# A change to a kernel

A Trainium2 kernel in raw Bass. Each change is traced through the code before it is run; then its result is given, and at the end why.

## The inputs

From the reference program:

~~~python
kernel_name = 'mk_xattn_ffn_d1_seqx_r4_78f309'
~~~

The reference program's inputs, by name, type and shape:

~~~text
x: float32 [8, 256, 256]
ctx_1024: float32 [8, 256, 256]
L0_xattn_Wq: float32 [256, 256]
L0_xattn_bq: float32 [256]
L0_xattn_Wk: float32 [256, 256]
L0_xattn_bk: float32 [256]
L0_xattn_Wv: float32 [256, 256]
L0_xattn_bv: float32 [256]
L0_xattn_Wo: float32 [256, 256]
L0_xattn_bo: float32 [256]
L0_ffn_moe_router: float32 [256, 8]
L0_ffn_moe_w13: float32 [8, 256, 1024]
L0_ffn_moe_w2: float32 [8, 512, 256]
~~~

## The kernel

This version passes the check below. Parts that the changes do not touch are left out, as marked.

~~~python
from contextlib import ExitStack
import concourse.bass as bass
from concourse import mybir
F32 = mybir.dt.float32
F32R = mybir.dt.float32r
BF16 = mybir.dt.bfloat16
I32 = mybir.dt.int32
U32 = mybir.dt.uint32
ALU = mybir.AluOpType
ACT = mybir.ActivationFunctionType
AX_X = mybir.AxisListType.X
P = 128
EPS = 1e-5
TOP = 2
def at_least(engine, semaphore, count):
    if not (isinstance(count, int) and count <= 0):
        engine.wait_ge(semaphore, count)
def own(engine, semaphore):
    engine.wait_ge(semaphore, 1)
def xattn_moe(nc, x, ctx_in, wq, bq, wk, bk, wv, bv, wo, bo, router, w13, w2, out):
    B, S, D = x.shape
    NE, _, F2 = w13.shape
    F = F2 // 2
    T = B * S
    KD = D // P
    KF = F // P
    NS = S // P
    NBLK = (TOP * T + NE * (P - 1)) // P
    NMETA = NBLK + 1
    ROWS = NE * T
    SCALE = float(D) ** -0.5
    assert KD == 2 and NS == 2 and S == 256 and F == 512 and out.shape[0] == T + P
    xn_dram = nc.dram_tensor("xn_dram", (T + P, D), F32).ap()
    table = nc.dram_tensor("token_table", (ROWS + P, 2), I32).ap()
    with ExitStack() as ctx:
        def sb(name, shape, dt=F32):
            return ctx.enter_context(nc.sbuf_tensor(name, shape, dt))
        def bank(name):
            return ctx.enter_context(nc.psum_tensor(name, [P, 512], F32))
        def sem(name):
            return ctx.enter_context(nc.semaphore(name))
        w13_hi = sb("w13_hi", [P, NE * KD * F2], F32R)
        w13_lo = sb("w13_lo", [P, NE * KD * F2], F32R)
        w13_raw = sb("w13_raw", [P, F2])
# ... lines 45 to 47 left out
        before = sb("before", [P, P], BF16)
        ones_b = sb("ones_b", [P, P], BF16)
        expert_no = sb("expert_no", [P, NS, TOP, NE])
        expert_row = sb("expert_row", [P, NS, NE])
# ... lines 52 to 54 left out
        bT = sb("bT", [P, KD, D])
# ... lines 56 to 64 left out
        c_val = sb("c_val", [P, NS, D])
        xn = sb("xn", [P, NS, D])
        xnT = sb("xnT", [P, KD, S])
        cT = sb("cT", [P, KD, S])
        qT = sb("qT", [P, KD, S])
        probs = sb("probs", [P, NS, S])
        pT = sb("pT", [P, NS, S])
        zT = sb("zT", [P, KD, S])
        x1 = sb("x1", [P, NS, D])
# ... lines 74 to 76 left out
        spare = x_res[:, 1, :].bitcast(I32).rearrange("p (c w) -> p c w", w=2)
        wq_sb, wk_sb, wv_sb, wo_sb, woT = probs, pT, zT, x1, xn2
        bq_wide, bv_wide = (x2T[:, n, :].rearrange("p (k c) -> p k c", k=KD) for n in range(2))
        st = sb("st", [P, 2, NS, 6])
# ... lines 81 to 91 left out
        top_i = sb("top_i", [P, NS, 8], U32)
        top_f = sb("top_f", [P, NS, TOP])
        onehot = sb("onehot", [P, NS, TOP, NE])
        member = sb("member", [P, NS, NE], BF16)
        so_far = sb("so_far", [P, NE], BF16)
        pos = sb("pos", [P, NS, NE])
        picked = sb("picked", [P, NS, TOP, NE])
        slot_f = sb("slot_f", [P, NS, TOP])
        slot = sb("slot", [P, NS, TOP], I32)
        gap = sb("gap", [P, NS])
        egap = sb("egap", [P, NS])
        egap1 = sb("egap1", [P, NS])
        entry = sb("entry", [P, NS, TOP, 2], I32)
        entry_f = entry[:].bitcast(F32)
        cnt = sb("cnt", [P, NE])
        over = xn[:, 0, 0:NE * (T // P)].rearrange("p (e n) -> p e n", e=NE)
# ... lines 108 to 116 left out
        tab_g = sb("tab_g", [P, 2, 2], I32)
        tab_s = sb("tab_s", [P, 2, 2], I32)
        xgT_hi = sb("xgT_hi", [P, KD, P], F32R)
        xgT_lo = sb("xgT_lo", [P, KD, P], F32R)
        xg, y = c_turn, x_ln
        sg, h = (z[:].rearrange("p k d -> p (k d)") for z in (xnT, probs))
        hT = zT[:].rearrange("p k (j c) -> p (k j) c", c=P)
        banks = [bank(f"bank{n}") for n in range(8)]
        X, C, Q, SC, PT, Z, O, M = banks
        G, U, XG, HT, Y = banks[:5]
        s_wq, s_wk, s_wv, s_wo, s_small = (sem(f"s_{n}") for n in ("wq", "wk", "wv", "wo", "small"))
        s_xl, s_xs, s_raw, s_hi, s_lo = (sem(f"s_{n}") for n in ("xl", "xs", "raw", "hi", "lo"))
        s_w2 = sem("s_w2")
        s_zeroed, s_filled = sem("s_zeroed"), sem("s_filled")
        s_const, s_pre, s_wide, s_spare = (sem(f"s_{n}") for n in ("const", "pre", "wide", "spare"))
        s_fold, s_folded = sem("s_fold"), sem("s_folded")
        s_xn, s_xnT, s_XT, s_CT, s_cT, s_cturn, s_cval = (
            sem(f"s_{n}") for n in ("xn", "xnT", "XT", "CT", "cT", "cturn", "cval"))
        s_Q, s_qT, s_QB, s_qbk, s_S, s_max, s_nb, s_exp, s_rinv = (
            sem(f"s_{n}") for n in ("Q", "qT", "QB", "qbk", "S", "max", "nb", "exp", "rinv"))
        s_PT, s_pT, s_Z, s_zT, s_O, s_x1, s_xb = (
            sem(f"s_{n}") for n in ("PT", "pT", "Z", "zT", "O", "x1", "xb"))
        s_st1, s_ve1, s_rs1, s_st2, s_ve2, s_rs2, s_xn2, s_X2, s_x2T = (
            sem(f"s_{n}") for n in ("st1", "ve1", "rs1", "st2", "ve2", "rs2", "xn2", "X2", "x2T"))
        s_bn1, s_bn2 = sem("s_bn1"), sem("s_bn2")
        s_store_x1, s_store_xn = sem("s_store_x1"), sem("s_store_xn")
        s_L, s_log, s_topv, s_topi, s_topf, s_gap, s_egap, s_eg1, s_hot, s_mem, s_acc = (
            sem(f"s_{n}") for n in ("L", "log", "topv", "topi", "topf", "gap", "egap", "eg1", "hot", "mem", "acc"))
        s_POS, s_pos, s_pick, s_slotf, s_slot, s_w0, s_w1, s_tok, s_scat = (
            sem(f"s_{n}") for n in ("POS", "pos", "pick", "slotf", "slot", "w0", "w1", "tok", "scat"))
        s_CNT, s_m, s_meta = sem("s_CNT"), sem("s_m"), sem("s_meta")
        s_tabg = [sem(f"s_tabg{n}") for n in range(2)]
        s_tabs = [sem(f"s_tabs{n}") for n in range(2)]
        s_gath = [sem(f"s_gath{n}") for n in range(2)]
        s_XG, s_xgh, s_xgl, s_G, s_U, s_silu, s_h, s_HT, s_hT, s_Y, s_y, s_add = (
            sem(f"s_{n}") for n in ("XG", "xgh", "xgl", "G", "U", "silu", "h", "HT", "hT", "Y", "y", "add"))
        x_v = x.rearrange("b (s p) d -> b p s d", p=P)
        c_v = ctx_in.rearrange("b (s p) d -> b p s d", p=P)
        w13_v = w13.rearrange("e (k p) f -> (e k) p f", p=P)
        w2_v = w2.rearrange("e (k p) d -> e p k d", p=P)
        rows_v = out[0:T].rearrange("(b s p) d -> b p s d", p=P, s=NS)
        xn_v = xn_dram[0:T].rearrange("(b s p) d -> b p s d", p=P, s=NS)
        def part(i):
            if not isinstance(i, int):
                return True, True, True, True
            return -1 <= i < B - 1, 0 <= i < B, 1 <= i <= B, 2 <= i <= B + 1
        def batches(engine, step):
            for i in range(-1, 3):
                step(i)
            with engine.Fori(3, B - 2) as i:
                step(i)
            for i in range(B - 2, B + 2):
                step(i)
        LAST_SPLIT = B + 1 + 3
        BEHIND = range(LAST_SPLIT + 1, NE * KD)
        def blocks(engine, step):
            for b in range(3):
                step(0, b)
            with engine.Fori(1, (NBLK - 3) // 2) as j:
                step(j, 1)
                step(j, 2)
            for b in range(NBLK - 2, NBLK + 1):
                step(0, b)
        assert NBLK % 2 == 1
        block = ctx.enter_context(nc.Block())
        @block.sync
        def _(sp):
            def kp(w):
                return w.rearrange("(k p) d -> p k d", p=P)
            def norm_operand(b):
                at_least(sp, s_xn, b)
                sp.dma_start(x_ln[:], x_v[b]).then_inc(s_xl, 16)
            def turn_operand(b):
                at_least(sp, s_CT, b)
                sp.dma_start(c_turn[:], c_v[b]).then_inc(s_cturn, 16)
            def raw(n):
                at_least(sp, s_lo, n)
                sp.dma_start(w13_raw[:], w13_v[n]).then_inc(s_raw, 16)
            sp.dma_start(wq_sb[:], kp(wq)).then_inc(s_wq, 16)
            sp.dma_start(wk_sb[:], kp(wk)).then_inc(s_wk, 16)
            norm_operand(0)
            turn_operand(0)
            with nc.allow_non_contiguous_dma("three bias vectors turned into columns"):
                for n, b in enumerate((bq, bk, bv)):
                    sp.dma_start(bias_col[:, n, :], b.rearrange("(k p) -> p k", p=P)).then_inc(s_small, 16)
            sp.dma_start(bo_row[0:1, :], bo.rearrange("(a d) -> a d", a=1)).then_inc(s_small, 16)
            sp.dma_start(wo_sb[:], kp(wo)).then_inc(s_wo, 16)
            sp.dma_start(wv_sb[:], kp(wv)).then_inc(s_wv, 16)
            sp.dma_start(router_sb[:], kp(router)).then_inc(s_small, 16)
            raw(0)
            norm_operand(1)
            sp.wait_ge(s_pre, 1)
# ... lines 209 to 215 left out
            turn_operand(1)
            raw(1)
            raw(2)
            def step(i):
                nxt, cur, prev, prev2 = part(i)
                p = i - 1
                more = not isinstance(i, int) or i < B - 2
                if more and cur:
                    norm_operand(i + 2)
                if cur:
                    at_least(sp, s_Z, i)
                    sp.dma_start(c_val[:], c_v[i]).then_inc(s_cval, 16)
                if more and cur:
                    turn_operand(i + 2)
                if not isinstance(i, int) or i >= 0:
                    raw(i + 3)
                if cur:
                    sp.dma_start(w2_sb[:, bass.ds(i * (KF * D), KF * D)].rearrange("p (k d) -> p k d", k=KF),
                                 w2_v[i]).then_inc(s_w2, 16)
                if prev:
                    sp.wait_ge(s_x1, p + 1)
                    sp.dma_start(rows_v[p], x1[:]).then_inc(s_store_x1, 16)
                if cur:
                    if isinstance(i, int) and i == 0:
                        sp.wait_ge(s_zeroed, 32)
                        sp.wait_ge(s_filled, 32)
                    at_least(sp, s_x1, i)
                    sp.dma_start(x_res[:], x_v[i]).then_inc(s_xs, 16)
                if prev:
                    sp.wait_ge(s_xn2, p + 1)
                    sp.dma_start(xn_v[p], xn2[:]).then_inc(s_store_xn, 16)
            batches(sp, step)
            for n in BEHIND:
                raw(n)
            def first_row(j, c):
                return sp.value_load(meta[0:1, 1, bass.ds(2 * j + c, 1)], min_val=0, max_val=ROWS)
            def rows_gather(j, c):
                r = first_row(j, c)
                sp.dma_start(tab_g[:, c % 2, :], table[bass.ds(r, P), :]).then_inc(s_tabg[c % 2], 16)
            def rows_scatter(j, c):
                r = first_row(j, c)
                sp.dma_start(tab_s[:, c % 2, :], table[bass.ds(r, P), :]).then_inc(s_tabs[c % 2], 16)
            sp.wait_ge(s_meta, 1)
            sp.wait_ge(s_scat, 16 * B * NS * TOP)
            rows_gather(0, 0)
            rows_gather(0, 1)
            def load_rows(j, c):
                b = 2 * j + c
                if not isinstance(b, int) or b + 2 < NBLK:
                    sp.wait_ge(s_gath[c % 2], 16 * (j + c // 2 + 1))
                    rows_gather(j, c + 2)
                if not isinstance(b, int) or b < NBLK:
                    at_least(sp, s_add, 16 * (b - 1))
                    rows_scatter(j, c)
            blocks(sp, load_rows)
            sp.wait_ge(s_add, 16 * NBLK)
            sp.wait_ge(s_store_x1, 16 * B)
            sp.wait_ge(s_zeroed, 32)
        @block.scalar
        def _(act):
            def folded(count, dst, src):
                act.wait_ge(s_fold, count)
                nc.scalar.activation(dst, src, ACT.Copy).then_inc(s_folded, 1)
            def high(n):
                act.wait_ge(s_raw, 16 * (n + 1))
                nc.scalar.activation(w13_hi[:, bass.ds(n * F2, F2)], w13_raw[:], ACT.Copy).then_inc(s_hi, 1)
            high(0)
            folded(1, bT[:].rearrange("p k d -> p (k d)"), Z[:])
            def step(i):
                nxt, cur, prev, prev2 = part(i)
                n, p, pp = i + 1, i - 1, i - 2
                if nxt:
                    act.wait_ge(s_XT, n + 1)
                    nc.scalar.activation(xnT[:].rearrange("p k d -> p (k d)"), X[:], ACT.Copy).then_inc(s_xnT, 1)
                if cur:
                    act.wait_ge(s_nb, i + 1)
                    at_least(act, s_rinv, i)
                    for s in range(NS):
                        nc.scalar.activation(probs[:, s, :], SC[:, s * S:(s + 1) * S], ACT.Exp,
                                             bias=nbias[:, s:s + 1], scale=SCALE,
                                             accum_out=rowsum[:, s:s + 1]).then_inc(s_exp, 1)
                if nxt:
                    act.wait_ge(s_CT, n + 1)
                    nc.scalar.activation(cT[:].rearrange("p k d -> p (k d)"), C[:], ACT.Copy).then_inc(s_cT, 1)
                if isinstance(i, int) and i == 0:
                    high(2)
                if isinstance(i, int) and i == -1:
                    folded(2, small[:], M[:, 0:2 * KD + 1])
                    folded(3, woT[:].rearrange("p k d -> p (k d)"), PT[:])
                    high(1)
                if prev2:
                    act.wait_ge(s_gap, pp + 1)
                    nc.scalar.activation(egap[:], gap[:], ACT.Exp).then_inc(s_egap, 1)
                if cur:
                    act.wait_ge(s_PT, i + 1)
                    at_least(act, s_Z, i)
                    nc.scalar.activation(pT[:].rearrange("p k d -> p (k d)"), PT[:], ACT.Copy).then_inc(s_pT, 1)
                if isinstance(i, int) and i == 0:
                    folded(5, bvo[:], O[:, 0:D])
                if nxt:
                    act.wait_ge(s_Q, n + 1)
                    for m in range(KD):
                        nc.scalar.activation(qT[:, m, :], Q[:, m * S:(m + 1) * S], ACT.Identity,
                                             bias=small[:, m:m + 1]).then_inc(s_qT, 1)
                if isinstance(i, int) and i == -1:
                    folded(4, mvo[:].rearrange("p k d -> p (k d)"), SC[:])
                if not isinstance(i, int) or i >= 0:
                    high(i + 3)
                if cur:
                    act.wait_ge(s_Z, i + 1)
                    nc.scalar.activation(zT[:].rearrange("p k d -> p (k d)"), Z[:], ACT.Copy).then_inc(s_zT, 1)
                if prev:
                    act.wait_ge(s_X2, p + 1)
                    nc.scalar.activation(x2T[:].rearrange("p k d -> p (k d)"), X[:], ACT.Copy).then_inc(s_x2T, 1)
            batches(act, step)
            for n in BEHIND:
                high(n)
            def expert(j, c):
                b = 2 * j + c
                cur = not isinstance(b, int) or b < NBLK
                nxt = not isinstance(b, int) or b + 1 < NBLK
                if cur:
                    act.wait_ge(s_G, b + 1)
                    at_least(act, s_h, b)
                    nc.scalar.activation(sg, G[:], ACT.Silu).then_inc(s_silu, 1)
                if nxt:
                    act.wait_ge(s_XG, b + 2)
                    nc.scalar.activation(xgT_hi[:].rearrange("p k d -> p (k d)"), XG[:, 0:D], ACT.Copy).then_inc(s_xgh, 1)
                if not isinstance(b, int) or b >= 1:
                    act.wait_ge(s_Y, b)
                    act.wait_ge(s_tabs[(c + 1) % 2], 16 * (j + (c - 1) // 2 + 1))
                    at_least(act, s_add, 16 * (b - 2))
                    q = (c + 1) % 2
                    nc.scalar.activation(y[:, q, :], Y[:, 0:D], ACT.Copy,
                                         scale=tab_s[:, q, 1:2].bitcast(F32)).then_inc(s_y, 1)
            act.wait_ge(s_XG, 1)
            nc.scalar.activation(xgT_hi[:].rearrange("p k d -> p (k d)"), XG[:, 0:D], ACT.Copy).then_inc(s_xgh, 1)
            blocks(act, expert)
        @block.gpsimd
        def _(pool):
# ... lines 356 to 365 left out
            kw = dict(channel_multiplier=0, allow_small_or_imprecise_dtypes=True)
            g.iota(expert_no[:], [[0, NS], [0, TOP], [1, NE]], base=0, **kw).then_inc(s_const, 1)
            g.iota(expert_row[:], [[0, NS], [T, NE]], base=0, **kw).then_inc(s_const, 1)
            g.iota(block_edge[:], [[0, NE], [P, T // P]], base=0, **kw).then_inc(s_const, 1)
            g.iota(block_no[:], [[1, NMETA], [0, NE]], base=0, **kw).then_inc(s_const, 1)
            g.iota(entry[:, :, :, 0], [[P, NS], [0, TOP]], base=-S, channel_multiplier=1).then_inc(s_tok, 1)
            def rstd_of(which, s_in, s_eps, s_out, count):
                pool.wait_ge(s_in, count)
                g.tensor_scalar(var_eps[:, which, :], mv[:, which, :, 1], EPS, None, ALU.add).then_inc(s_eps, 1)
                pool.wait_ge(s_eps, count)
                g.tensor_tensor(rstd[:, which, :], var_eps[:, which, :], minus_half[:], ALU.pow).then_inc(s_out, 1)
            pool.wait_ge(s_pre, 2)
            rstd_of(0, s_st1, s_ve1, s_rs1, 1)
            def step(i):
                nxt, cur, prev, prev2 = part(i)
                n, p, pp = i + 1, i - 1, i - 2
                more = not isinstance(i, int) or i < B - 2
                if more:
                    rstd_of(0, s_st1, s_ve1, s_rs1, i + 3)
                if prev:
                    rstd_of(1, s_st2, s_ve2, s_rs2, p + 1)
                if cur:
                    pool.wait_ge(s_xs, 16 * (i + 1))
                    if isinstance(i, int):
                        pool.wait_ge(s_folded, 5)
                    for s in range(NS):
                        g.tensor_tensor(x_res[:, s, :], x_res[:, s, :], bvo[:], ALU.add).then_inc(s_xb, 1)
                if isinstance(i, int) and i == 1:
                    pool.wait_ge(s_filled, 32)
                if prev2:
                    pool.wait_ge(s_tok, 2 * pp + 2)
                    pool.wait_ge(s_slot, pp + 1)
                    pool.wait_ge(s_w1, pp + 1)
                    own(pool, s_const)
                    for s in range(NS):
                        for k in range(TOP):
                            g.indirect_dma_start(
                                out=table[:, :], out_offset=bass.IndirectOffsetOnAxis(ap=slot[:, s, k:k + 1], axis=0),
                                in_=entry[:, s, k, :], in_offset=None).then_inc(s_scat, 16)
            batches(pool, step)
            def gather(j, c):
                q = c % 2
                pool.wait_ge(s_tabg[q], 16 * (j + c // 2 + 1))
                own(pool, s_const)
                g.indirect_dma_start(
                    out=xg[:, q, :], out_offset=None, in_=xn_dram[:, :],
                    in_offset=bass.IndirectOffsetOnAxis(ap=tab_g[:, q, 0:1], axis=0)).then_inc(s_gath[q], 16)
            pool.wait_ge(s_store_xn, 16 * B)
            pool.wait_ge(s_store_x1, 16 * B)
# ... lines 415 to 417 left out
            def expert(j, c):
                b = 2 * j + c
                if not isinstance(b, int) or b + 2 < NBLK:
                    pool.wait_ge(s_XG, b + 1)
                    gather(j, c + 2)
                if not isinstance(b, int) or b >= 1:
                    q = (c + 1) % 2
                    pool.wait_ge(s_y, b)
                    at_least(pool, s_add, 16 * (b - 1))
                    own(pool, s_const)
                    g.indirect_dma_start(
                        out=out[:, :], out_offset=bass.IndirectOffsetOnAxis(ap=tab_s[:, q, 0:1], axis=0),
                        in_=y[:, q, :], in_offset=None, compute_op=ALU.add).then_inc(s_add, 16)
            blocks(pool, expert)
        @block.vector
        def _(dve):
# ... lines 434 to 436 left out
            v.memset(ones_b[:], 1.0).then_inc(s_wide, 1)
            v.memset(so_far[:], 0.0).then_inc(s_acc, 1)
            v.memset(minus_half[:], -0.5).then_inc(s_pre, 1)
            def norm_stats(which, src, s_bn, s_out, count):
                for s in range(NS):
                    v.bn_stats(st[:, which, s, :], src(s)).then_inc(s_bn, 1)
                for s in range(NS):
                    dve.wait_ge(s_bn, NS * (count - 1) + s + 1)
                    own(dve, s_pre)
                    w = v.bn_aggr(mv[:, which, s, :], st[:, which, s, :])
                w.then_inc(s_out, 1)
            def norm_in_stats(b):
                dve.wait_ge(s_xl, 16 * (b + 1))
                at_least(dve, s_xn, b)
                norm_stats(0, lambda s: x_ln[:, s, :], s_bn1, s_st1, b + 1)
            def norm_in(b):
                dve.wait_ge(s_rs1, b + 1)
                at_least(dve, s_XT, b)
                for s in range(NS):
                    w = v.tensor_scalar(xn[:, s, :], x_ln[:, s, :], mv[:, 0, s, 0:1], rstd[:, 0, s:s + 1],
                                        ALU.subtract, ALU.mult)
                w.then_inc(s_xn, 1)
            norm_in_stats(0)
            norm_in(0)
            dve.wait_ge(s_small, 80)
            dve.wait_ge(s_wide, 2)
            for k in range(KD):
                v.tensor_scalar(bq_wide[:, k, :], ones_f[:], bias_col[:, 0, k:k + 1], None, ALU.mult).then_inc(s_wide, 1)
                v.tensor_scalar(bv_wide[:, k, :], ones_f[:], bias_col[:, 2, k:k + 1], None, ALU.mult).then_inc(s_wide, 1)
            def low(n):
                dve.wait_ge(s_hi, n + 1)
                at = bass.ds(n * F2, F2)
                v.tensor_tensor(w13_lo[:, at], w13_raw[:], w13_hi[:, at].bitcast(F32), ALU.subtract).then_inc(s_lo, 1)
            low(0)
            def step(i):
                nxt, cur, prev, prev2 = part(i)
                n, p, pp = i + 1, i - 1, i - 2
                more = not isinstance(i, int) or i < B - 2
                if cur:
                    dve.wait_ge(s_S, i + 1)
                    at_least(dve, s_nb, i)
                    v.tensor_reduce(smax[:], SC[:].rearrange("p (s k) -> p s k", s=NS), AX_X, ALU.max).then_inc(s_max, 1)
                    dve.wait_ge(s_max, 2 * i + 1)
                    dve.wait_ge(s_qbk, i + 1)
                    v.scalar_tensor_tensor(out=full_max[:], in0=smax[:], scalar=SCALE, in1=qbk[:],
                                           op0=ALU.mult, op1=ALU.add).then_inc(s_max, 1)
                    dve.wait_ge(s_max, 2 * i + 2)
                    at_least(dve, s_exp, NS * i)
                    v.tensor_tensor(nbias[:], qbk[:], full_max[:], ALU.subtract).then_inc(s_nb, 1)
                if more:
                    norm_in_stats(i + 2)
                if isinstance(i, int) and i == 0:
                    low(2)
                if prev2:
                    dve.wait_ge(s_L, pp + 1)
                    at_least(dve, s_topi, NS * pp)
# ... lines 493 to 497 left out
                    for s in range(NS):
                        dve.wait_ge(s_topv, NS * pp + s + 1)
                        own(dve, s_pre)
                        v.max_index(top_i[:, s, :], top_v[:, s, :], logits[:, s, :]).then_inc(s_topi, 1)
                    v.tensor_tensor(gap[:], top_v[:, :, 1], top_v[:, :, 0], ALU.subtract).then_inc(s_gap, 1)
                    dve.wait_ge(s_topi, NS * pp + NS)
                    v.tensor_copy(top_f[:], top_i[:, :, 0:TOP]).then_inc(s_topf, 1)
                    dve.wait_ge(s_topf, pp + 1)
                    v.tensor_tensor(onehot[:], expert_no[:], top_f[:].unsqueeze(3).to_broadcast([P, NS, TOP, NE]),
                                    ALU.is_equal).then_inc(s_hot, 1)
                    dve.wait_ge(s_hot, pp + 1)
                    at_least(dve, s_acc, NS * pp + 1)
                    v.tensor_tensor(member[:], onehot[:, :, 0, :], onehot[:, :, 1, :], ALU.add).then_inc(s_mem, 1)
                if prev:
                    dve.wait_ge(s_O, p + 1)
# ... lines 513 to 516 left out
                    for s in range(NS):
                        w = v.scalar_tensor_tensor(out=x1[:, s, :], in0=O[:, s * D:(s + 1) * D], scalar=rinv[:, s:s + 1],
                                                   in1=x_res[:, s, :], op0=ALU.mult, op1=ALU.add)
                    w.then_inc(s_x1, 1)
                if nxt:
                    dve.wait_ge(s_QB, n + 1)
                    dve.wait_ge(s_folded, 2)
                    at_least(dve, s_nb, n)
                    v.tensor_scalar(qbk[:], M[:, 32:32 + NS], small[:, 2 * KD:2 * KD + 1], SCALE,
                                    ALU.add, ALU.mult).then_inc(s_qbk, 1)
                if prev:
                    dve.wait_ge(s_x1, p + 1)
                    norm_stats(1, lambda s: x1[:, s, :], s_bn2, s_st2, p + 1)
                if more:
                    norm_in(i + 2)
                if cur:
                    dve.wait_ge(s_exp, NS * (i + 1))
                    at_least(dve, s_x1, i)
                    v.reciprocal(rinv[:], rowsum[:]).then_inc(s_rinv, 1)
                if prev:
                    dve.wait_ge(s_rs2, p + 1)
                    at_least(dve, s_store_xn, 16 * p)
                    for s in range(NS):
                        w = v.tensor_scalar(xn2[:, s, :], x1[:, s, :], mv[:, 1, s, 0:1], rstd[:, 1, s:s + 1],
                                            ALU.subtract, ALU.mult)
                    w.then_inc(s_xn2, 1)
                if prev2:
                    dve.wait_ge(s_POS, pp + 1)
                    v.tensor_tensor(pos[:].rearrange("p s e -> p (s e)"), M[:, 64:64 + NS * NE],
                                    expert_row[:].rearrange("p s e -> p (s e)"), ALU.add).then_inc(s_pos, 1)
                    dve.wait_ge(s_acc, NS * pp + 1)
                    for s in range(NS):
                        v.tensor_tensor(so_far[:], so_far[:], member[:, s, :], ALU.add).then_inc(s_acc, 1)
                        dve.wait_ge(s_acc, NS * pp + s + 2)
                    dve.wait_ge(s_pos, pp + 1)
                    for k in range(TOP):
                        w = v.tensor_tensor(picked[:, :, k, :], onehot[:, :, k, :], pos[:], ALU.mult)
                    w.then_inc(s_pick, 1)
                    dve.wait_ge(s_egap, pp + 1)
                    v.tensor_scalar(egap1[:], egap[:], 1.0, None, ALU.add).then_inc(s_eg1, 1)
                    dve.wait_ge(s_pick, pp + 1)
                    v.tensor_reduce(slot_f[:], picked[:], AX_X, ALU.add).then_inc(s_slotf, 1)
                    at_least(dve, s_scat, 16 * NS * TOP * pp)
                    dve.wait_ge(s_tok, 2 * pp + 1)
                    v.tensor_scalar(entry[:, :, :, 0], entry[:, :, :, 0], float(S), None, ALU.add).then_inc(s_tok, 2)
                    dve.wait_ge(s_slotf, pp + 1)
                    v.tensor_copy(slot[:], slot_f[:]).then_inc(s_slot, 1)
                    dve.wait_ge(s_eg1, pp + 1)
                    v.reciprocal(entry_f[:, :, 0, 1], egap1[:]).then_inc(s_w0, 1)
                    dve.wait_ge(s_w0, pp + 1)
                    v.tensor_tensor(entry_f[:, :, 1, 1], egap[:], entry_f[:, :, 0, 1], ALU.mult).then_inc(s_w1, 1)
                if isinstance(i, int) and i == -1:
                    low(1)
                if not isinstance(i, int) or i >= 0:
                    low(i + 3)
            batches(dve, step)
            def link(ins, n):
                ins.then_inc(s_m, 1)
                dve.wait_ge(s_m, n)
            dve.wait_ge(s_CNT, 1)
            link(v.tensor_copy(cnt[:], M[:, 0:NE]), 1)
            link(v.tensor_tensor(over, cnt[:].unsqueeze(2).to_broadcast([P, NE, T // P]), block_edge[:], ALU.is_gt), 2)
            link(v.tensor_reduce(nblk[:], over, AX_X, ALU.add), 3)
            link(v.tensor_tensor_scan(ends[:], ones_f[:, 0:NE], nblk[:], 0.0, ALU.mult, ALU.add), 4)
            link(v.tensor_tensor(done, block_no[:], ends[:].unsqueeze(1).to_broadcast([P, NMETA, NE]), ALU.is_ge), 5)
            link(v.tensor_tensor(done_n, done, nblk[:].unsqueeze(1).to_broadcast([P, NMETA, NE]), ALU.mult), 6)
            link(v.tensor_reduce(blk_e[:], done, AX_X, ALU.add), 7)
            link(v.tensor_reduce(blk_s[:], done_n, AX_X, ALU.add), 8)
            link(v.tensor_tensor(blk_j[:], block_no[:, :, 0], blk_s[:], ALU.subtract), 9)
            link(v.tensor_scalar(blk_j[:], blk_j[:], float(P), None, ALU.mult), 10)
            link(v.scalar_tensor_tensor(out=blk_r[:], in0=blk_e[:], scalar=float(T), in1=blk_j[:],
                                        op0=ALU.mult, op1=ALU.add), 11)
            link(v.tensor_scalar(meta[:, 0, :], blk_e[:], float(NE - 1), None, ALU.min), 12)
            v.tensor_scalar(meta[:, 1, :], blk_r[:], float(ROWS), None, ALU.min).then_inc(s_meta, 1)
            for n in BEHIND:
                low(n)
            def tokens_low(b):
                dve.wait_ge(s_xgh, b + 1)
                v.tensor_tensor(xgT_lo[:].rearrange("p k d -> p (k d)"), XG[:, 0:D],
                                xgT_hi[:].rearrange("p k d -> p (k d)").bitcast(F32), ALU.subtract).then_inc(s_xgl, 1)
            tokens_low(0)
            def expert(j, c):
                b = 2 * j + c
                if not isinstance(b, int) or b < NBLK:
                    dve.wait_ge(s_silu, b + 1)
                    dve.wait_ge(s_U, b + 1)
                    at_least(dve, s_HT, b)
                    v.tensor_tensor(h, sg, U[:], ALU.mult).then_inc(s_h, 1)
                    if not isinstance(b, int) or b + 1 < NBLK:
                        tokens_low(b + 1)
                    dve.wait_ge(s_HT, b + 1)
                    v.tensor_copy(zT[:].rearrange("p k d -> p (k d)"), HT[:]).then_inc(s_hT, 1)
            blocks(dve, expert)
        @block.tensor
        def _(pe):
            t = nc.tensor
            def turned(dst, src, cols):
                for s in range(src.shape[1]):
                    for k in range(cols):
                        w = t.transpose(dst[:, k * src.shape[1] * P + s * P:k * src.shape[1] * P + (s + 1) * P],
                                        src[:, s, k * P:(k + 1) * P], ident[:])
                return w
            def fold_biases():
                pe.wait_ge(s_small, 80)
                pe.wait_ge(s_wide, 6)
                for n, wt in ((0, wk_sb), (1, wq_sb)):
                    for m in range(KD):
                        for k in range(KD):
                            t.matmul(M[:, n * KD + m:n * KD + m + 1], wt[:, k, m * P:(m + 1) * P],
                                     bias_col[:, n, k:k + 1], start=(k == 0), stop=(k == KD - 1))
                for k in range(KD):
                    w = t.matmul(M[:, 2 * KD:2 * KD + 1], bq_wide[:, k, :], bias_col[:, 1, k:k + 1],
                                 start=(k == 0), stop=(k == KD - 1))
                w.then_inc(s_fold, 1)
            def turn_wo():
                pe.wait_ge(s_const, 4)
                pe.wait_ge(s_wo, 16)
                turned(PT, wo_sb, KD).then_inc(s_fold, 1)
            def fold_values():
                pe.wait_ge(s_wv, 16)
                pe.wait_ge(s_folded, 3)
                for m in range(KD):
                    for k in range(KD):
                        w = t.matmul(SC[:, m * D:(m + 1) * D], wv_sb[:, k, m * P:(m + 1) * P], woT[:, k, :],
                                     start=(k == 0), stop=(k == KD - 1))
                w.then_inc(s_fold, 1)
            def fold_value_bias():
                for k in range(KD):
                    t.matmul(O[:, 0:D], bv_wide[:, k, :], woT[:, k, :], start=(k == 0), stop=False)
                t.matmul(O[:, 0:D], ones_f[0:1, :], bo_row[0:1, :], start=False, stop=True).then_inc(s_fold, 1)
# ... lines 647 to 654 left out
            def step(i):
# ... lines 656 to 699 left out
                def project(m):
                    for k in range(KD):
                        w = t.matmul(Q[:, m * S:(m + 1) * S], bT[:, k, m * P:(m + 1) * P], xnT[:, k, :],
                                     start=(k == 0), stop=(k == KD - 1))
                    return w
# ... lines 705 to 720 left out
                if nxt:
                    project(1).then_inc(s_Q, 1)
                if isinstance(i, int) and i == -1:
                    fold_values()
                if isinstance(i, int) and i == 0:
                    fold_value_bias()
                if prev2:
                    pe.wait_ge(s_mem, pp + 1)
                    if nxt:
                        pe.wait_ge(s_qbk, n + 1)
                    pe.wait_ge(s_acc, NS * pp + 1)
                    for s in range(NS):
                        o = M[:, 64 + s * NE:64 + (s + 1) * NE]
                        t.matmul(o, before[:], member[:, s, :], start=True, stop=False)
                        w = t.matmul(o, ones_b[:], so_far[:], start=False, stop=(s == 0))
                        if s == 1:
                            w = t.matmul(o, ones_b[:], member[:, 0, :], start=False, stop=True)
                    w.then_inc(s_POS, 1)
                if cur:
                    pe.wait_ge(s_pT, i + 1)
                    pe.wait_ge(s_cval, 16 * (i + 1))
                    for m in range(KD):
                        for k in range(NS):
                            w = t.matmul(Z[:, m * S:(m + 1) * S], c_val[:, k, m * P:(m + 1) * P], pT[:, k, :],
                                         start=(k == 0), stop=(k == NS - 1))
                    w.then_inc(s_Z, 1)
                if prev:
                    pe.wait_ge(s_xn2, p + 1)
                    turned(X, xn2, KD).then_inc(s_X2, 1)
            batches(pe, step)
            pe.wait_ge(s_acc, NS * B + 1)
            t.matmul(M[:, 0:NE], ones_b[:], so_far[:], start=True, stop=True).then_inc(s_CNT, 1)
            def turn_tokens(j, c):
                pe.wait_ge(s_gath[c % 2], 16 * (j + c // 2 + 1))
                for k in range(KD):
                    w = t.transpose(XG[:, k * P:(k + 1) * P], xg[:, c % 2, k * P:(k + 1) * P], ident[:])
                w.then_inc(s_XG, 1)
            pe.wait_ge(s_meta, 1)
            turn_tokens(0, 0)
            pe.wait_ge(s_lo, NE * KD)
            pe.wait_ge(s_w2, 16 * NE)
            def expert_of(j, c):
                return pe.value_load(meta[0:1, 0, bass.ds(2 * j + c, 1)], min_val=0, max_val=NE - 1)
            def up(dst, e, column):
                first = True
                for x_part, w_part in ((xgT_hi, w13_hi), (xgT_hi, w13_lo), (xgT_lo, w13_hi)):
                    for k in range(KD):
                        w = t.matmul(dst[:], x_part[:, k, :], w_part[:, bass.ds(e * (KD * F2) + (k * F2 + column), F)],
                                     start=first, stop=(x_part is xgT_lo and k == KD - 1))
                        first = False
                return w
            def expert(j, c):
                b = 2 * j + c
                if not isinstance(b, int) or b < NBLK:
                    e = expert_of(j, c)
                    pe.wait_ge(s_xgl, b + 1)
                    at_least(pe, s_silu, b)
                    up(G, e, 0).then_inc(s_G, 1)
                    at_least(pe, s_h, b)
                    up(U, e, F).then_inc(s_U, 1)
                if not isinstance(b, int) or b + 1 < NBLK:
                    turn_tokens(j, c + 1)
                if not isinstance(b, int) or b >= 1:
                    e = expert_of(j, c - 1)
                    pe.wait_ge(s_hT, b)
                    at_least(pe, s_y, b - 1)
                    for k in range(KF):
                        w = t.matmul(Y[:, 0:D], hT[:, k, :], w2_sb[:, bass.ds(e * (KF * D) + k * D, D)],
                                     start=(k == 0), stop=(k == KF - 1))
                    w.then_inc(s_Y, 1)
                if not isinstance(b, int) or b < NBLK:
                    pe.wait_ge(s_h, b + 1)
                    for k in range(KF):
                        w = t.transpose(HT[:, k * P:(k + 1) * P], h[:, k * P:(k + 1) * P], ident[:])
                    w.then_inc(s_HT, 1)
            blocks(pe, expert)
_INS = ["x", "ctx_1024", "L0_xattn_Wq", "L0_xattn_bq", "L0_xattn_Wk", "L0_xattn_bk", "L0_xattn_Wv", "L0_xattn_bv",
        "L0_xattn_Wo", "L0_xattn_bo", "L0_ffn_moe_router", "L0_ffn_moe_w13", "L0_ffn_moe_w2"]
def kernel(**inputs):
# ... lines 800 to 805 left out
    for name in _INS:
        a = _np.ascontiguousarray(inputs[name])
        arrays[f"in_{name}_dram"] = a
        args.append(nc.dram_tensor(f"in_{name}_dram", a.shape, _mybir.dt.from_np(a.dtype), kind="ExternalInput").ap())
    shape = inputs["x"].shape
    tokens = shape[0] * shape[1]
    args.append(nc.dram_tensor("out_0_dram", (tokens + 128, shape[2]), _mybir.dt.float32, kind="ExternalOutput").ap())
# ... lines 813 to 816 left out
~~~

## The check

Each version is built for the chip and then run in the instruction-level simulator with its race detector on. The run must end, and the outputs must be finite and agree with the reference within bounds. A version can fail by a data race, a semaphore race, a deadlock, NaN or inf, wrong values, a read of memory that it has not written, or a refusal by the build. The simulator fills memory that was never written with NaN and refuses most reads of bytes that still belong to an earlier tile.

## Change 1, to the kernel above

~~~diff
--- before.py
+++ after.py
@@ -126,7 +126,7 @@
         G, U, XG, HT, Y = banks[:5]
         s_wq, s_wk, s_wv, s_wo, s_small = (sem(f"s_{n}") for n in ("wq", "wk", "wv", "wo", "small"))
         s_xl, s_xs, s_raw, s_hi, s_lo = (sem(f"s_{n}") for n in ("xl", "xs", "raw", "hi", "lo"))
-        s_w2 = sem("s_w2")
+        s_w2, s_rooms = sem("s_w2"), sem("s_rooms")
         s_zeroed, s_filled = sem("s_zeroed"), sem("s_filled")
         s_const, s_pre, s_wide, s_spare = (sem(f"s_{n}") for n in ("const", "pre", "wide", "spare"))
         s_fold, s_folded = sem("s_fold"), sem("s_folded")
@@ -167,8 +167,17 @@
                 step(i)
             for i in range(B - 2, B + 2):
                 step(i)
-        LAST_SPLIT = B + 1 + 3
-        BEHIND = range(LAST_SPLIT + 1, NE * KD)
+        EARLY, LATE = B + 4, B + 6
+        rooms = {EARLY: (c_val, pT), LATE: (bT, xnT)}
+        assert NE * KD == LATE + 2
+        def at_end(i):
+            return EARLY + 1 if isinstance(i, int) and i == B + 1 else i + 3
+        def through_raw(n):
+            return n - sum(n > m for m in rooms) if isinstance(n, int) else n
+        def halves_of(n):
+            if isinstance(n, int) and n in rooms:
+                return [(room[:].rearrange("p a d -> p (a d)"), c * F, F) for c, room in enumerate(rooms[n])]
+            return [(w13_raw[:], 0, F2)]
         def blocks(engine, step):
             for b in range(3):
                 step(0, b)
@@ -190,8 +199,13 @@
                 at_least(sp, s_CT, b)
                 sp.dma_start(c_turn[:], c_v[b]).then_inc(s_cturn, 16)
             def raw(n):
-                at_least(sp, s_lo, n)
+                free = n - 1 if isinstance(n, int) and n - 1 in rooms else n
+                at_least(sp, s_lo, free)
                 sp.dma_start(w13_raw[:], w13_v[n]).then_inc(s_raw, 16)
+            def raw_in_rooms(n, used, count):
+                sp.wait_ge(used, count)
+                for src, at, cols in halves_of(n):
+                    sp.dma_start(src, w13_v[n][:, at:at + cols]).then_inc(s_rooms, 16)
             sp.dma_start(wq_sb[:], kp(wq)).then_inc(s_wq, 16)
             sp.dma_start(wk_sb[:], kp(wk)).then_inc(s_wk, 16)
             norm_operand(0)
@@ -228,7 +242,10 @@
                 if more and cur:
                     turn_operand(i + 2)
                 if not isinstance(i, int) or i >= 0:
-                    raw(i + 3)
+                    raw(at_end(i))
+                if isinstance(i, int) and i == B:
+                    raw_in_rooms(EARLY, s_Z, B)
+                    raw_in_rooms(LATE, s_Q, B)
                 if cur:
                     sp.dma_start(w2_sb[:, bass.ds(i * (KF * D), KF * D)].rearrange("p (k d) -> p k d", k=KF),
                                  w2_v[i]).then_inc(s_w2, 16)
@@ -245,8 +262,7 @@
                     sp.wait_ge(s_xn2, p + 1)
                     sp.dma_start(xn_v[p], xn2[:]).then_inc(s_store_xn, 16)
             batches(sp, step)
-            for n in BEHIND:
-                raw(n)
+            raw(LATE + 1)
             def first_row(j, c):
                 return sp.value_load(meta[0:1, 1, bass.ds(2 * j + c, 1)], min_val=0, max_val=ROWS)
             def rows_gather(j, c):
@@ -277,13 +293,20 @@
                 act.wait_ge(s_fold, count)
                 nc.scalar.activation(dst, src, ACT.Copy).then_inc(s_folded, 1)
             def high(n):
-                act.wait_ge(s_raw, 16 * (n + 1))
-                nc.scalar.activation(w13_hi[:, bass.ds(n * F2, F2)], w13_raw[:], ACT.Copy).then_inc(s_hi, 1)
+                if isinstance(n, int) and n in rooms:
+                    act.wait_ge(s_rooms, 32 * (1 + (n == LATE)))
+                else:
+                    act.wait_ge(s_raw, 16 * (through_raw(n) + 1))
+                for src, at, cols in halves_of(n):
+                    w = nc.scalar.activation(w13_hi[:, bass.ds(n * F2 + at, cols)], src, ACT.Copy)
+                w.then_inc(s_hi, 1)
             high(0)
             folded(1, bT[:].rearrange("p k d -> p (k d)"), Z[:])
             def step(i):
                 nxt, cur, prev, prev2 = part(i)
                 n, p, pp = i + 1, i - 1, i - 2
+                if isinstance(i, int) and i == B + 1:
+                    high(EARLY)
                 if nxt:
                     act.wait_ge(s_XT, n + 1)
                     nc.scalar.activation(xnT[:].rearrange("p k d -> p (k d)"), X[:], ACT.Copy).then_inc(s_xnT, 1)
@@ -320,7 +343,7 @@
                 if isinstance(i, int) and i == -1:
                     folded(4, mvo[:].rearrange("p k d -> p (k d)"), SC[:])
                 if not isinstance(i, int) or i >= 0:
-                    high(i + 3)
+                    high(at_end(i))
                 if cur:
                     act.wait_ge(s_Z, i + 1)
                     nc.scalar.activation(zT[:].rearrange("p k d -> p (k d)"), Z[:], ACT.Copy).then_inc(s_zT, 1)
@@ -328,8 +351,8 @@
                     act.wait_ge(s_X2, p + 1)
                     nc.scalar.activation(x2T[:].rearrange("p k d -> p (k d)"), X[:], ACT.Copy).then_inc(s_x2T, 1)
             batches(act, step)
-            for n in BEHIND:
-                high(n)
+            high(LATE)
+            high(LATE + 1)
             def expert(j, c):
                 b = 2 * j + c
                 cur = not isinstance(b, int) or b < NBLK
@@ -465,13 +488,17 @@
                 v.tensor_scalar(bv_wide[:, k, :], ones_f[:], bias_col[:, 2, k:k + 1], None, ALU.mult).then_inc(s_wide, 1)
             def low(n):
                 dve.wait_ge(s_hi, n + 1)
-                at = bass.ds(n * F2, F2)
-                v.tensor_tensor(w13_lo[:, at], w13_raw[:], w13_hi[:, at].bitcast(F32), ALU.subtract).then_inc(s_lo, 1)
+                for src, first, cols in halves_of(n):
+                    at = bass.ds(n * F2 + first, cols)
+                    w = v.tensor_tensor(w13_lo[:, at], src, w13_hi[:, at].bitcast(F32), ALU.subtract)
+                w.then_inc(s_lo, 1)
             low(0)
             def step(i):
                 nxt, cur, prev, prev2 = part(i)
                 n, p, pp = i + 1, i - 1, i - 2
                 more = not isinstance(i, int) or i < B - 2
+                if isinstance(i, int) and i == B + 1:
+                    low(EARLY)
                 if cur:
                     dve.wait_ge(s_S, i + 1)
                     at_least(dve, s_nb, i)
@@ -568,7 +595,7 @@
                 if isinstance(i, int) and i == -1:
                     low(1)
                 if not isinstance(i, int) or i >= 0:
-                    low(i + 3)
+                    low(at_end(i))
             batches(dve, step)
             def link(ins, n):
                 ins.then_inc(s_m, 1)
@@ -588,8 +615,8 @@
                                         op0=ALU.mult, op1=ALU.add), 11)
             link(v.tensor_scalar(meta[:, 0, :], blk_e[:], float(NE - 1), None, ALU.min), 12)
             v.tensor_scalar(meta[:, 1, :], blk_r[:], float(ROWS), None, ALU.min).then_inc(s_meta, 1)
-            for n in BEHIND:
-                low(n)
+            low(LATE)
+            low(LATE + 1)
             def tokens_low(b):
                 dve.wait_ge(s_xgh, b + 1)
                 v.tensor_tensor(xgT_lo[:].rearrange("p k d -> p (k d)"), XG[:, 0:D],
~~~

### Trace

1. Hunks in order.
   - New semaphore `s_rooms` beside `s_w2`.
   - `LAST_SPLIT`/`BEHIND` give way to `EARLY`, `LATE`, `rooms`, `at_end`, `through_raw` and `halves_of`. These name `c_val`, `pT`, `bT`, `xnT` as landing buffers.
   - Sync: `raw` gets a different `s_lo` count; `raw_in_rooms` adds four DMAs on `s_rooms`, issued at i == B; the tail becomes `raw(LATE + 1)`.
   - Scalar: `high` takes its wait from `s_rooms` or `s_raw` and may run in two halves; `high(EARLY)` moves to the head of step B+1; the tail is `high(LATE)`, `high(LATE + 1)`.
   - Vector: `low` is split and moved in the same way.

2. Sizes. `s_w2` reaches 16*B and is awaited at 16*NE, so B = NE. With KD = 2 the new assert says 2*NE = B + 8, so B = NE = 8. Then EARLY = 12, LATE = 14, and the chunks are 0..15. Each room is [P, 2, 256], which is 512 columns = F, and two of them hold F2 = 1024. `w13_v[n][:, at:at + cols]` uses at = 0 and 512. The shapes fit. All four rooms are fp32 in SBUF, legal for a DMA and for both engines.

3. Are chunks still processed in order, so that `s_hi` and `s_lo` keep their meaning? Vector runs low(0), low(1) in step -1, low(2) and low(3) in step 0, and i+3 up to low(11) in step 8. Step 9 has low(12) at the head and low(13) at the end, followed by low(14) and low(15). Scalar has the same order. The Fori covers i = 3, 4, 5, giving chunks 6, 7, 8; `at_end` and `through_raw` leave a symbolic value alone. After two halves one increment is attached to the second, on a strict FIFO engine. The order holds.

4. Are the `s_raw` counts right? DMAs through `w13_raw` are 0..11, 13, 15. `through_raw(13)` = 12, so the wait is 16*13, the thirteenth transfer. `through_raw(15)` = 13, so the wait is 16*14. Both match. Reuse: raw(13) waits for `s_lo` >= 12, which is low(11), the last reader of `w13_raw`, since chunk 12 bypasses it. raw(15) waits for 14, which is low(13). Each also covers the scalar read, because low waits on `s_hi`. Only one raw transfer is in flight at a time. Closed.

5. Are `c_val` and `pT` free when EARLY lands? Sync at i = 8 runs `raw(11)`, then `sp.wait_ge(s_Z, 8)`. The eighth `s_Z` is on the last matmul of batch 7, which reads `c_val` and `pT`. PE waited `s_pT` 8 and `s_cval` 128 before it, so the old writers are also finished. Closed for the printed accesses.

6. Are `bT` and `xnT` free when LATE lands? `sp.wait_ge(s_Q, 8)` is met by `project(1)` for n = 7, in PE step 6. Other readers of `xnT`, such as the one behind `s_QB`, lie in left-out lines. The preceding `s_Z` wait comes from step 7, where `nxt` is false, and PE matmuls complete in program order, so step 6 work is done. Later `sg` is the same memory as `xnT`; the first Silu needs `s_G`, and PE needs `s_lo` >= 16 before it, so low(14) and high(14) are finished. Closed.

7. Deadlock? Sync in step 8 now blocks on `s_Z` = 8. Z of batch 7 needs `c_val` 7, whose DMA was issued in sync step 7, and vector and scalar step 7, whose chunk 10 also came in sync step 7. None of the printed waits on this path needs a later sync instruction. The stores after the block wait for `s_x1` and `s_xn2` = 8, which come from vector step 8, later than Z anyway. `high(12)` at the head of step 9 needs the room DMAs, issued in step 8. Sync's `raw(13)` needs low(11), at the end of vector step 8. No cycle appears.

8. What does the `s_rooms` wait of chunk 12 prove? Sync issues at i = 8:
   `raw_in_rooms(EARLY, s_Z, B)`: DMA into `c_val`, +16; DMA into `pT`, +16.
   `raw_in_rooms(LATE, s_Q, B)`: DMA into `bT`, +16; DMA into `xnT`, +16.
   Between the pairs stands only `sp.wait_ge(s_Q, 8)`. PE reached that count in step 6, before the `s_Z` = 8 already awaited. So it holds nothing back, and all four transfers can be in flight on one semaphore.

9. Scalar in step 9 runs `act.wait_ge(s_rooms, 32)`, from `32 * (1 + (n == LATE))` with n = 12. Total increments are 64. Can 32 be reached before the EARLY pair lands? Per the Trainium skill's DMA page, each participating SDMA engine adds its own +1, completion is not FIFO per issuing engine, and two in-flight DMAs sharing a semaphore can satisfy an earlier count through the later one's engines. For example, `c_val` 16, `pT` 10, `bT` 6 makes 32 with part of `pT` still unwritten. The strongly ordered increment orders only within one SDMA engine.

10. Does another edge order the LATE issue after scalar's wait, or EARLY completion before it? `high(12)` waits on `s_rooms` alone. Vector's low(12) inherits from `s_hi`. Nothing in sync waits on `s_rooms`. So the wait for 32 can be met by different sets of increments, and the scalar read of `pT` or `c_val` may meet a DMA write still under way. No line closes this.

11. Does the surrounding code avoid the form? `s_small` is awaited at its full 80, `s_w2` at its full 128, and the table and gather streams have one semaphore per parity. The pattern of step 9 is new here. The wait of chunk 14, at 64, covers all four transfers and is sound. The fault is confined to the 32.

12. Weighing. Order, sizes, reuse of `w13_raw` and freedom of the rooms all hold on the printed lines. The one fault is the shared `s_rooms`: the count 32 is ambiguous while the LATE pair is in flight. The ambiguity exists whatever the actual timing, and the unordered read of `pT` or `c_val` is its consequence. The forecast is a semaphore race at scalar's wait for chunk 12, with a data race on those rooms as the nearer alternative.

Verdict before the run: it fails with a semaphore race (chance of passing: 7 in 100).

### Result

The version failed with a semaphore race.

~~~text
SemaphoreRace: Activation (I-643) waits for semaphore $111 s_rooms >= 32, which can be met by SP (I-198) (incremented it to 16), SP (I-199) (incremented it to 32) and also by SP (I-201) (incremented it to 48), SP (I-202) (incremented it to 64): on hardware the wait may pass after either.
~~~

## Trying a fix

Steps 8 to 10 found this fault: chunk 12's wait, I-643 at `s_rooms` >= 32, means the EARLY transfers I-198 and I-199, but the LATE transfers I-201 and I-202 can also supply its counts. Each pair needs its own semaphore, awaited at that pair's full 32.

~~~diff
--- before.py
+++ after.py
@@ -127,5 +127,5 @@
         s_wq, s_wk, s_wv, s_wo, s_small = (sem(f"s_{n}") for n in ("wq", "wk", "wv", "wo", "small"))
         s_xl, s_xs, s_raw, s_hi, s_lo = (sem(f"s_{n}") for n in ("xl", "xs", "raw", "hi", "lo"))
-        s_w2, s_rooms = sem("s_w2"), sem("s_rooms")
+        s_w2 = sem("s_w2")
         s_zeroed, s_filled = sem("s_zeroed"), sem("s_filled")
         s_const, s_pre, s_wide, s_spare = (sem(f"s_{n}") for n in ("const", "pre", "wide", "spare"))
@@ -170,4 +170,5 @@
         EARLY, LATE = B + 4, B + 6
         rooms = {EARLY: (c_val, pT), LATE: (bT, xnT)}
+        s_rooms = {n: sem(f"s_rooms{n}") for n in rooms}
         assert NE * KD == LATE + 2
         def at_end(i):
@@ -206,5 +207,5 @@
                 sp.wait_ge(used, count)
                 for src, at, cols in halves_of(n):
-                    sp.dma_start(src, w13_v[n][:, at:at + cols]).then_inc(s_rooms, 16)
+                    sp.dma_start(src, w13_v[n][:, at:at + cols]).then_inc(s_rooms[n], 16)
             sp.dma_start(wq_sb[:], kp(wq)).then_inc(s_wq, 16)
             sp.dma_start(wk_sb[:], kp(wk)).then_inc(s_wk, 16)
@@ -295,5 +296,5 @@
             def high(n):
                 if isinstance(n, int) and n in rooms:
-                    act.wait_ge(s_rooms, 32 * (1 + (n == LATE)))
+                    act.wait_ge(s_rooms[n], 32)
                 else:
                     act.wait_ge(s_raw, 16 * (through_raw(n) + 1))
~~~

Each semaphore now receives exactly two increments of 16, and its only wait asks for both, so no other transfer can meet it. The four transfers may still overlap. One semaphore more is used, and no wait is added, so no new cycle arises. The remaining risk is a second fault hidden behind the first, likely a left-out line that still uses one of the four rooms. Chance of passing: 88 in 100.

The patched version passed the check.

The run confirms that one semaphore per room pair, awaited at 32, clears the reported race, and that no further fault showed in the simulator; the patched version was not run on a chip. The patch cures the fault. It adds no wait, and the two pairs may still overlap; it gives up one more semaphore. The run did not test the hunks one by one. The printed lines show no other place to mend.

## Why change 1 failed

The deciding rule is in the Trainium skill's DMA page: the engines of a DMA finish independently and each posts its own +1, so a later DMA can fill an earlier one's count. Before the change, chunks 12 and 14 landed in `w13_raw`, where `raw(n)` waited for `s_lo` before the next transfer on `s_raw`. On a chip scalar could read `c_val` or `pT` before the weights land, leaving wrong `w13_hi` values. That is harm by the page; not run.

The trace in hindsight. Steps 8 to 10 decided it, and they hold: nothing keeps the LATE pair back until scalar's wait or the EARLY landing.

Recounted: chunks 0..11, 13 and 15 make 14 transfers on `s_raw`, with waits 16*13 and 16*14 for the last two; `s_small` totals 80.

Steps 5 and 6 rested partly on left-out lines for other users of the rooms. The patched version leaves the rooms and the `s_Z` and `s_Q` waits as they were and passes, which supports steps 5 to 7 in the simulator. The data race that step 12 names as an alternative would come from the same wait and goes with it.

To carry over. When DMAs of two groups increment one semaphore, check that a wait for the first group's total cannot be met while the second group is in flight; if the second group's increments are ordered neither after that wait nor after all the increments that it counts, give each group its own semaphore, awaited in full, or let the wait ask for the total of both groups.
